# A change to a kernel

A Trainium2 kernel in raw Bass. Each change is traced through the code before it is run; then its result is given, and at the end why.

## The inputs

From the reference program:

~~~python
kernel_name = 'mk_prb_d1_jaxref_r4_4b6281'
~~~

The reference program's inputs, by name, type and shape:

~~~text
L0_attn_hidden_states: float32 [1, 2048, 512]
L0_attn_in_proj_w: float32 [2048, 512]
L0_attn_conv_w: float32 [1024, 4]
L0_attn_conv_b: float32 [1024]
L0_attn_x_proj_w: float32 [64, 1024]
L0_attn_dt_proj_w: float32 [1024, 32]
L0_attn_dt_proj_b: float32 [1024]
L0_attn_A: float32 [1024, 16]
L0_attn_D: float32 [1024]
L0_attn_out_proj_w: float32 [512, 1024]
L0_ffn_gate_w: float32 [64, 512]
L0_ffn_w_gate: float32 [64, 512, 352]
L0_ffn_w_up: float32 [64, 512, 352]
L0_ffn_w_down: float32 [64, 352, 512]
L0_ffn_sw_gate: float32 [512, 704]
L0_ffn_sw_up: float32 [512, 704]
L0_ffn_sw_down: float32 [704, 512]
~~~

## The kernel

This version passes the check below. Parts that the changes do not touch are left out, as marked.

~~~python
import concourse.bass as bass
from concourse import mybir
from concourse.alu_op_type import AluOpType as ALU
from contextlib import ExitStack
F32 = mybir.dt.float32
U32 = mybir.dt.uint32
F32R = mybir.dt.float32r
ACT = mybir.ActivationFunctionType
AX = mybir.AxisListType
T, H = 2048, 512
DI, NS = 1024, 16
TC = 512
NC = T // TC
E, CAP, I = 64, 64, 352
NP = E // 2
ROW = H + E
EPS = 1e-5
SLOTS = NC * 2 * NS
NBB, NW1, NHI = 3, 5, 3
LAT, XT, CP, CPD, N0, CT0, ST0, DT1, SLACK0, COLD, GT, C1 = 200, 30000, 24000, 3000, 60000, 22000, 66000, 5, 100, 2000, 0, 10
ORDER = (0, 1, 2, 3)
WPE, WACT, WDVE, WPOOL = 100, 100, 100, 100
NGU, NWD, NHT, NB, NH, NPX, NYO = 8, 2, 2, 3, 16, 0, 1
XS = {(c, hf): () for c in range(NC) for hf in range(2)}
T0, D0, D1 = 56000, 10000, 7250
SH0, SHD = 45000, 75000
E0, DE = 440000, 19000
CS, SCAN, NORM = 9000, 660, 18000
TABLES = {ACT.Exp: (0,), ACT.Tanh: (0, 18), ACT.Silu: (18,), ACT.Sqrt: (3,), ACT.Ln: (5,)}
class Line:
    def __init__(self, sem, slack=100):
        self.sem, self.n, self.todo, self.met, self.clock = sem, 0, [], {}, 0.0
        self.slack, self.table, self.warm = slack, None, None
    when = {}
    def wait(self, *marks):
        for sem, value in marks:
            if self.met.get(id(sem), 0) < value:
                self.met[id(sem)] = value
                self.todo.append(lambda e, s=sem, v=value: e.wait_ge(s, v))
    def do(self, name, *args, **kw):
        self.n += 1
        self.todo.append(lambda e: self.call(e, name, args, kw).then_inc(self.sem, 1))
        if name == "activation" and args[2] in TABLES and self.table not in TABLES[args[2]]:
            self.table = TABLES[args[2]][0]
            self.clock += 1280
        Line.when[id(self.sem), self.n] = self.clock + LAT
        return (self.sem, self.n)
    @staticmethod
# ... lines 49 to 80 left out
    def run(self, e):
        for f in self.todo:
            f(e)
class Port:
    clock = 0.0
    def __init__(self, sem):
        self.sem, self.n = sem, 0
    def start(self, line, f, kb):
        self.n += 16
        line.todo.append(lambda e: f(e).then_inc(self.sem, 16))
        Port.clock = max(Port.clock, line.clock + 1300) + kb * 1024 / 350
        Line.when[id(self.sem), self.n] = Port.clock + 700
        return (self.sem, self.n)
    def load(self, line, out, in_, kb, **kw):
        return self.start(line, lambda e: e.dma_start(out, in_, **kw), kb)
    def gather(self, line, out, in_, idx, kb):
        return self.start(line, lambda e: e.indirect_dma_start(
            out, None, in_, bass.IndirectOffsetOnAxis(ap=idx, axis=0)), kb)
    def scatter_add(self, line, out, in_, idx, kb):
        return self.start(line, lambda e: e.indirect_dma_start(
            out, bass.IndirectOffsetOnAxis(ap=idx, axis=0), in_, None, compute_op=ALU.add), 2 * kb)
class Slot:
    def __init__(self, ap, port=None):
        self.ap, self.port, self.free, self.busy = ap, port, [], False
    def release(self, *marks):
        self.free, self.busy = list(marks), False
class Plan:
    def __init__(self):
        self.marks, self.tasks, self.later, self.now = {}, [], [], 0.0
    def add(self, due, gen, lead=20000, after=()):
        self.later.append((due, len(self.later) + len(self.tasks), gen, lead, after))
    def begin(self):
        for t in list(self.later):
            due, n, gen, lead, after = t
            if due - lead <= self.now and all(k in self.marks for k in after):
                self.later.remove(t)
                self.step([due, n, gen, None], None)
    def step(self, t, got):
        try:
            t[3] = t[2].send(got)
        except StopIteration:
            return
        if len(t[3]) > 4:
            t[0] = t[3][4]
        if t not in self.tasks:
            self.tasks.append(t)
            self.tasks.sort(key=lambda t: t[:2])
    def ready(self, marks):
        return max([Line.when[id(s), v] for s, v in marks], default=0.0)
# ... lines 130 to 149 left out
        return min(best.values(), key=lambda b: b[0]) if best else None
# ... lines 151 to 176 left out
def moe_mamba(nc, x, in_w, conv_w, conv_b, x_w, dt_w, dt_b, A, D, out_w,
              gate_w, w_gate, w_up, w_down, s_up, s_down, ident, fold, down_iota, slot_iota, out):
    tab = nc.dram_tensor("tab", [T + CAP, ROW], F32, kind="Internal").ap()
    bc_d = nc.dram_tensor("bc_d", [NC, 2 * NS, TC], F32, kind="Internal").ap()
    xn_d = nc.dram_tensor("xn_d", [NC, 128, 8 * TC], F32, kind="Internal").ap()
    dtw2_d = nc.dram_tensor("dtw2_d", [2, 96, 512], F32, kind="Internal").ap()
    inw_d, sup_d, gtw_d, xw_d, dtw_d, ow_d, sd_d = (
        nc.dram_tensor(name, w.shape, F32, kind="Internal").ap() for name, w in (
# ... lines 185 to 188 left out
    with ctx:
        SIZE = 53120 - 9 * TC - (NW1 + NHI) * 512
        arena = ctx.enter_context(nc.sbuf_tensor("arena", [128, SIZE], F32))
        xn2 = ctx.enter_context(nc.sbuf_tensor("xn2", [128, 8 * TC], F32R))
        ring = ctx.enter_context(nc.sbuf_tensor("ring", [128, NW1 * 512], F32R))
        first = ctx.enter_context(nc.sbuf_tensor("first", [128, NHI * 512], F32R))
        ts = ctx.enter_context(nc.sbuf_tensor("ts", [128, TC], F32R))
        idx = ctx.enter_context(nc.sbuf_tensor("idx", [128, NP], U32))
        idx_odd = ctx.enter_context(nc.sbuf_tensor("idx_odd", [CAP, NP], U32))
        banks = [ctx.enter_context(nc.psum_tensor(f"bank{i}", [128, 512], F32)) for i in range(8)]
        used = [0]
        def room(words):
            used[0] += words
            assert used[0] <= SIZE, used[0]
            return arena[:, used[0] - words:used[0]]
        def sem(name):
            return ctx.enter_context(nc.semaphore(name))
        def port(name):
            return Port(sem(name))
        pe, act, dve, pool = (Line(sem(n), w) for n, w in (
            ("s_pe", WPE), ("s_act", WACT), ("s_dve", WDVE), ("s_pool", WPOOL)))
        pe.warm = 0
        sp = Line(sem("s_sp"))
        plan = Plan()
        marks, add = plan.marks, plan.add
        idn = room(128)
        A_sb, D_sb = room(8 * NS), room(8)
        cw, cb, dtb = room(32), room(8), room(8)
        cwh, cbh = room(32), room(8)
        ssm, fold_sb = room(TC), room(128)
        CT = [room(4 * NS) for _ in range(2)]
        state = room(8 * NS)
        halo = room(8 * 3)
        xt = [room(8 * TC) for _ in range(2)]
        dt, u = room(8 * TC), room(8 * TC)
        acc = [room(4 * TC) for _ in range(2)]
        bh = room((2 * NB + NH) * TC)
        b = [bh[:, i * 2 * TC:(i + 1) * 2 * TC] for i in range(NB)]
        h = [bh[:, (2 * NB + i) * TC:(2 * NB + i + 1) * TC] for i in range(NH)]
        xs = [h[i - 4] if i >= 4 else None for i in range(16)]
        bb = [Slot(room(TC), port(f"p_bb{i}")) for i in range(NBB)]
        w1 = [Slot(ring[:, i * 512:(i + 1) * 512], port(f"p_w1{i}")) for i in range(NW1)]
        w1_1 = [Slot(first[:, i * 512:(i + 1) * 512]) for i in range(NHI)]
        xp = [Slot(room(515)) for _ in range(2)]
        th = [Slot(room(512), port(f"p_th{i}")) for i in range(3)]
        px = [Slot(room(2 * TC)) for _ in range(NPX)]
        f_at = used[0]
        gu = [Slot(room(I), port(f"p_gu{i}")) for i in range(NGU)]
        wd = [Slot(room(2 * H), port(f"p_wd{i}")) for i in range(NWD)]
        xg = Slot(room(ROW), port("p_xg"))
        xgT = Slot(room(512))
        mact, mactT = Slot(room(384)), Slot(room(384))
        yo = [Slot(room(H)) for _ in range(NYO)]
        wc = [Slot(room(1)) for _ in range(2)]
        f_end = used[0]
        f = [f_at]
        def early(words):
            f[0] += words
            assert f[0] <= f_end
            return arena[:, f[0] - words:f[0]]
        sact = early(6 * TC)
        down, key = early(T // 2), early(T // 2)
# ... lines 251 to 255 left out
        dA = [Slot(banks[i]) for i in range(2)]
        hT = [Slot(banks[2 + i]) for i in range(NHT)]
        work = [Slot(banks[2 + NHT + i]) for i in range(6 - NHT)]
        chain = Slot(None)
        p_chain = port("p_chain")
        def blk4(ap):
            return ap.rearrange("p (k n) -> p k n", k=4)
        def tiles(d, c, o):
            return d[c * TC:(c + 1) * TC, o * 128:(o + 1) * 128].rearrange("(k p) e -> p k e", p=128)
        stores = []
        def stored(name, mark):
            marks[name] = mark
            stores.append(mark)
            return mark
        def slot_time(n):
            return T0 + (n * D0 if n < 32 else 32 * D0 + (n - 32) * D1)
        def const(name, dst, src, kb):
            marks[name] = port(f"c_{name}").load(sp, dst, src, kb)
        xtile = [Slot(xt[1][:, i * TC:(i + 1) * TC], port(f"p_xt{i}")) for i in range(4)]
        def load_tile(i):
            s = xtile[i % 4]
            marks["x", i] = s.port.load(sp, s.ap, x[i * 128:(i + 1) * 128, :], 256)
        for i in range(4):
            xtile[i].busy = True
            load_tile(i)
            if i == 1:
                const("ident", idn, ident, 64)
        const("cw", cw, conv_w, 16)
        const("cb", cb, conv_b, 4)
        marks["halo0"] = pool.do("memset", halo, 0.0)
        for s in th:
            s.free = [pool.do("memset", s.ap, 0.0)]
        marks["ssm0"] = pool.do("memset", ssm, 0.0)
        marks["sact0"] = pool.do("memset", sact, 0.0)
        marks["k64"] = pool.do("memset", k64, 0.0)
        marks["lg_d"] = pool.do("memset", lg_d, 1.0e30)
        pool.clock = 9000.0
        def more_x():
            for i in range(4, 16):
                yield sp, 60, [], []
                marks["xs", i] = port(f"p_xs{i}").load(sp, xs[i], x[i * 128:(i + 1) * 128, :], 256)
        def load_x(i):
            yield sp, 60, [("xs", 15)], [xtile[i % 4]]
            load_tile(i)
        def constants():
            yield sp, 60, [], []
            const("dtb", dtb, dt_b, 4)
            const("A", A_sb, A, 64)
            const("fold", fold_sb, fold, 64)
            const("D", D_sb, D, 4)
            const("siota", siota[0:64, :], slot_iota.to_broadcast([64, 64]), 16)
            yield sp, 60, [("xs", 15)], []
            const("down", down[0:64, :], down_iota.to_broadcast([64, T // 2]), 256)
            yield sp, 60, ["sact0"], []
            stored("tab0", port("p_zt").load(sp, tab[T:T + CAP, :], sact[0:64, 0:ROW], 144))
            stored("acc0", port("p_za").load(sp, out[T:T + CAP, :], sact[0:64, 0:H], 128))
        def half_taps():
            yield dve, 150, ["cw", "cb"], []
            dve.do("tensor_scalar", cwh, cw, 0.5, None, ALU.mult)
            marks["cwh"] = dve.do("tensor_scalar", cbh, cb, 0.5, None, ALU.mult)
        def copy_weights(name, dst, src, kb):
            yield sp, 60, [], []
            stored(("copy", name), port("p_copy" + "_".join(map(str, name))).load(sp, dst, src, kb))
        asked, part1 = [], {}
        pe_begin = (pe.sem, 0)
        def ask(src, name, words=512):
            k = len(asked)
            asked.append((src, name, words))
            marks["ask", k] = pe_begin
            return k
        def ask2(src, name):
            k = ask(src, name)
            add(-1e7 + k, in_parts(k), 1e9)
            return k
        def load_w1():
            for k in range(N_W1):
                yield sp, 0, [("ask", k)], [], 0
                src, name, words = asked[k]
                s, = yield sp, 60, [("copy", name)], [w1[k % NW1]], 0
                n = 96 if name[0] == "dt2" else 128
                marks["w1", k] = s.port.load(sp, s.ap[0:n, 0:words].bitcast(F32), src, words / 2)
        def w1_of(k):
            return w1[k % NW1]
        def plain(k):
            return w1_of(k).ap.bitcast(F32)
        Line.when[id(pe.sem), 0] = 0.0
        def in_parts(k):
            s, = yield act, 520, [("w1", k)], [w1_1]
            part1[k] = s
            marks["part1", k] = act.do("activation", s.ap, plain(k), ACT.Copy)
            yield pool, 1220, [("part1", k)], []
            marks["part2", k] = pool.do("tensor_tensor", w1_of(k).ap, plain(k), s.ap.bitcast(F32), ALU.subtract)
        def product(bk, k, go=True):
# ... lines 349 to 362 left out
        def measure(lo, hi):
            for i in range(lo, hi):
                yield dve, 790, [("xs" if lo else "x", i)], []
                m = dve.do("bn_stats", bst[:, i * 6:(i + 1) * 6], xs[i] if lo else xtile[i].ap)
                dve.wait(m)
                marks["mean", i] = dve.do("bn_aggr", mv2[:, i, :], bst[:, i * 6:(i + 1) * 6])
# ... lines 369 to 421 left out
        def store_norm(i):
            yield sp, 60, [("xn", i), ("xT_pe", i)], []
            m = stored(("tab", i), port(f"p_tab{i}").load(
                sp, tab[i * 128:(i + 1) * 128, 0:H], xtile[i % 4].ap, 256))
            xtile[i % 4].release(marks["xT_pe", i], m)
        def store_first():
            yield sp, 60, [("xT", k) for k in range(4)], []
            m = stored("xn0_st", port("p_xn0").load(sp, xn_d[0], xn2[:, :].bitcast(F32), 2048))
            for k in range(4):
                marks["xn_st", k] = m
        SESSIONS = ((0, "conv", "route", "up"), (1, "conv", "route", "up"), (2, "route", "up"),
                    (3, "route", "up"), (0, "gate"), (2, "conv"), (1, "gate"), (3, "conv"),
                    (2, "gate"), (3, "gate"))
        def in_xn2(what, g):
            q = [i for i, (chunk, *users) in enumerate(SESSIONS) if chunk == g and what in users][0]
            return [("xn2", q)] if q else [("xT", k) for k in range(4)]
        def users(q):
            g, *whats = SESSIONS[q]
            return ([("conv_pe", g, j) for j in range(8)] if "conv" in whats else []) + (
                [("gate_pe", g, j) for j in range(8)] if "gate" in whats else []) + (
                [("up_pe", g, i) for i in range(6)] if "up" in whats else []) + (
                [("route_pe", g)] if "route" in whats else [])
        def load_xn2():
            p_xn2 = port("p_xn2")
            for q in range(1, len(SESSIONS)):
                g = SESSIONS[q][0]
                yield sp, 60, users(q - 1) + [("xn_st", g * 4 + k) for k in range(4)] + (
                    ["xn0_st"] if q == 1 else []), []
                marks["xn2", q] = p_xn2.load(sp, xn2[:, :].bitcast(F32), xn_d[g], 2048)
        def route(g, first, before):
# ... lines 452 to 489 left out
            yield dve, 1000, [("e", g)] + ([] if first else [("scores", before)]), []
            m = dve.do("tensor_reduce", sm, e4, axis=AX.X, op=ALU.add)
            dve.wait(m)
            m = dve.do("reciprocal", rc, sm)
            dve.wait(m)
            m = dve.do("tensor_scalar", rc, rc, 0.5, None, ALU.mult)
            dve.wait(m)
            m = dve.do("tensor_tensor", e4, e4, rc.unsqueeze(2).to_broadcast([128, 4, 64]), ALU.mult)
            marks["half", g] = m
            yield sp, 60, [("half", g)], []
            stored(("scores", g), port(f"p_sc{g}").load(
                sp, tab[g * TC:(g + 1) * TC, H:ROW].rearrange("(k p) e -> p k e", p=128), e4, 128))
            bk, = yield pe, 440, [("mask", g)], [work]
            for k in range(4):
                m = pe.do("transpose", bk.ap[0:64, k * 128:(k + 1) * 128], r4[:, k, 0:64], idn)
            marks["mask_pe", g] = m
            yield dve, 600, [("mask_pe", g), "down"], []
            at = slice(g % 2 * TC, (g % 2 + 1) * TC)
            m = dve.do("tensor_tensor", key[half, at], bk.ap[0:64, :], down[0:64, at], ALU.mult)
            bk.release(m)
            marks["key", g] = m
        def dispatch():
            names = [("key", g) for g in range(NC)] + ["k64"]
            for r in range(CAP // 8):
                top = kall[:, r * 8:(r + 1) * 8]
                yield dve, 1130, names, []
                marks["top", r] = dve.do("max", top, key)
                yield dve, 1130, [("top", r)], []
                m = marks["rest", r] = dve.do("match_replace", key, top, key, 0.0)
                names = [("rest", r)]
            yield dve, 6000, names, []
            both = kboth[0:64, :]
            dve.do("tensor_copy", both[:, 0:64], kall[0:64, :])
            m = dve.do("tensor_scalar", both[:, 64:128], kall[64:128, :], -0.5 * T, 0.0, ALU.add, ALU.max)
            for r in range(CAP // 8):
                top = k64[0:64, r * 8:(r + 1) * 8]
                dve.wait(m)
                m = dve.do("max", top, both)
                dve.wait(m)
                m = dve.do("match_replace", both, top, both, 0.0)
            marks["best"] = m
            names = ["best"]
            kf, kt = k64[0:64, 0:64], k64[0:64, 64:128]
            yield dve, 800, names + ["siota"], []
            dve.do("stt", zslot[0:64, :], kf, 0.0, siota[0:64, :], ALU.is_equal, ALU.mult)
            m = dve.do("tensor_scalar", kt, kf, -1.0, float(T), ALU.mult, ALU.add)
            dve.wait(m)
            m = dve.do("tensor_tensor", kf, kt, zslot[0:64, :], ALU.add)
            dve.wait(m)
            marks["ids"] = dve.do("tensor_copy", kt, kf)
            bk, = yield pe, 110, ["ids"], [work]
            marks["ids_pe"] = pe.do("transpose", bk.ap[:, 0:128], k64, idn)
            yield dve, 300, ["ids_pe"], []
            a = bk.ap[:, 0:64].rearrange("p (i t) -> p i t", t=2)
            dve.do("tensor_copy", idx[0:64, :], a[0:64, :, 0])
            dve.do("tensor_copy", idx[64:128, :], a[64:128, :, 1])
            m = dve.do("tensor_copy", idx_odd[:, :], a[0:64, :, 1])
            bk.release(m)
            marks["idx"] = m
# ... lines 549 to 587 left out
        def xproj(c):
            kw = ask(xw_d, ("x",))
            bk, t = yield pe, 860, [("w1", kw), ("xt", c, 0), ("xt", c, 1)], [work, th]
            for j in range(0, 8, 2):
                if j:
                    yield pe, 860, [("xt", c, j), ("xt", c, j + 1)], []
                for q in range(2):
                    m = pe.do("matmul", bk.ap[q * 64:(q + 1) * 64, :], plain(kw)[:, (j + q) * 64:(j + q + 1) * 64],
                              xt[c % 2][:, (j + q) * TC:(j + q + 1) * TC], start=j == 0, stop=j == 6)
            w1_of(kw).release(m)
            marks["xproj_pe", c] = m
            yield act, 480, [("xproj_pe", c)], []
            m = marks["halves", c] = act.do("activation", t.ap, bk.ap[:, :], ACT.Copy)
            bk.release(m)
            bk, = yield pe, 860, [("halves", c), "fold"], [work]
            m = marks["fold_pe", c] = pe.do("matmul", bk.ap[:, :], fold_sb, t.ap, start=True, stop=True)
            t.release(m)
            yield act, 480, [("fold_pe", c)] + ([("dt_pe", c - 1, 7)] if c else []), []
            marks["ts1", c] = act.do("activation", ts[0:96, :], bk.ap[0:96, :], ACT.Copy)
            yield dve, 610, [("ts1", c)], []
            marks["ts", c] = dve.do("tensor_tensor", ts[32:64, :], bk.ap[32:64, :], ts[32:64, :].bitcast(F32),
                                    ALU.subtract)
            yield act, 480, [("fold_pe", c), "ssm0"] + ([("bc", c - 1), ("CT_pe", c - 1)] if c else []), []
            m = marks["ssm", c] = act.do("activation", ssm[96:128, :], bk.ap[96:128, :], ACT.Copy)
            bk.release(marks["ts", c], m)
        def store_bc(c):
            yield sp, 60, [("ssm", c)], []
            stored(("bc", c), port(f"p_bc{c}").load(sp, bc_d[c], ssm[96:128, :], 64))
        def turn_C(c):
            bk, = yield pe, 440, [("ssm", c)], [work]
            for k in range(4):
                m = pe.do("transpose", bk.ap[:, k * 128:(k + 1) * 128], ssm[:, k * 128:(k + 1) * 128], idn)
            marks["CT_pe", c] = m
            yield act, 250, [("CT_pe", c)] + ([] if c < 2 else [
                ("acc", c - 2, hf, tb) for hf in range(2) for tb in range(4)]), []
            m = act.do("activation", blk4(CT[c % 2]), blk4(bk.ap[:, :])[:, :, 112:128], ACT.Copy)
            bk.release(m)
            marks["CT", c] = m
        def dt_parts(hf, k):
            s, = yield act, 520, [("w1", k)], [w1_1]
            marks["part1", k] = act.do("activation", s.ap[0:96, :], plain(k)[0:96, :], ACT.Copy)
            yield pool, 1400, [("part1", k)], []
            pool.wait((pool.sem, pool.n))
            m = marks["part2", k] = pool.do("tensor_tensor", s.ap[64:96, :], plain(k)[64:96, :],
                                            s.ap[64:96, :].bitcast(F32), ALU.subtract)
            pool.wait(m)
            w1_of(k).release(m)
            part1[k] = s
            yield sp, 60, [("part2", k)], []
            marks["dt_st", hf] = m = stored(("copy", ("dt2", hf)), port(f"p_dt2{hf}").load(
                sp, dtw2_d[hf], s.ap[0:96, :].bitcast(F32), 192))
        def dtproj(c, hf):
            if c:
                kw = ask(dtw2_d[hf], ("dt2", hf))
                ready, w = ("w1", kw), w1_of(kw)
            else:
                kw = ask(dtw_d[:, hf * 512:(hf + 1) * 512], ("dt",))
                add(-1e7 + kw, dt_parts(hf, kw), 1e9)
                ready = ("part2", kw)
            past, begin = [], c == hf == 0
            if c:
                n = place_of(c - 1, hf, NS - 1)
                past = [("b", 2 * n), ("b", 2 * n + 1), ("exp", 4 * n + 3)]
            for k in range(4):
                j = hf * 4 + k
                bk, = yield pe, 220, [ready, ("ts", c)], [work]
                if not c:
                    w = part1[kw]
                m = pe.do("matmul", bk.ap[:, :], w.ap[0:96, k * 128:(k + 1) * 128], ts[0:96, :],
                          start=True, stop=True)
                marks["dt_pe", c, j] = m
                if k == 3:
                    w.release(*([m] if c else [m, marks["dt_st", hf]]))
                s = slice(j * TC, (j + 1) * TC)
                if begin:
                    yield act, 580, [("dt_pe", c, j), "dtb"], []
                    marks["v", c, j] = act.do("activation", u[:, s], bk.ap[:, :], ACT.Abs, bias=dtb[:, j:j + 1])
                    marks["relu", c, j] = (bk, s, j)
                else:
                    yield act, 1150, [("dt_pe", c, j), "dtb"] + past, []
                    act.do("activation", u[:, s], bk.ap[:, :], ACT.Abs, bias=dtb[:, j:j + 1])
                    m = act.do("activation", dt[:, s], bk.ap[:, :], ACT.Relu, bias=dtb[:, j:j + 1])
                    bk.release(m)
                    marks["v", c, j] = marks["relu", c, j] = m
            if begin:
                for k in range(4):
                    add(-1e6, softplus_first(k, *marks.pop(("relu", 0, k))), 1e9)
                return
            uh = u[:, hf * 4 * TC:(hf + 1) * 4 * TC]
            yield act, 3600, [("v", c, hf * 4 + 3)], []
            m = act.do("activation", uh, uh, ACT.Exp, scale=-1.0)
            act.wait(m)
            marks["ln", c, hf] = act.do("activation", uh, uh, ACT.Ln, bias=1.0)
            line, ns = (pool, 2450) if c else (dve, 1300)
            for k in range(4):
                j = hf * 4 + k
                s = slice(j * TC, (j + 1) * TC)
                yield line, ns, [("ln", c, hf), ("relu", c, j), ("xt", c, j)], []
                m = line.do("tensor_tensor", dt[:, s], dt[:, s], u[:, s], ALU.add)
                marks["dt", c, j] = m
                line.wait(m)
                marks["u", c, j] = line.do("tensor_tensor", u[:, s], dt[:, s], xt[c % 2][:, s], ALU.mult)
# ... lines 690 to 703 left out
        def post(c, hf, k):
            j = hf * 4 + k
            by, = yield pe, 440, [("acc", c, hf, tb) for tb in range(4)], [work]
            for tb in range(4):
                m = pe.do("transpose", by.ap[:, tb * 128:(tb + 1) * 128],
                          acc[hf][:, tb * TC + k * 128:tb * TC + (k + 1) * 128], idn)
            marks["acc_free", c, hf, k] = m
            xj = xt[c % 2][:, j * TC:(j + 1) * TC]
            yield dve, 670, [("acc_free", c, hf, k), "D", ("u", c, j), ("xproj_pe", c)], []
            m = dve.do("stt", xj, xj, D_sb[:, j:j + 1], by.ap[:, :], ALU.mult, ALU.add)
            by.release(m)
            marks["sum", c, j] = m
# ... lines 716 to 730 left out
        def add_out(bk, t, dst, name, names):
            yield act, 480, [name], []
            m = marks["sb", name] = act.do("activation", t.ap, bk.ap[:, :], ACT.Copy)
            bk.release(m)
            yield pool, 1000, [("sb", name)] + names, [chain]
            m = stored(("added", name), p_chain.load(
                pool, dst, t.ap if len(dst.shape) == 2 else blk4(t.ap), 512, accum_op=ALU.add))
            chain.release(m)
            t.release(m)
# ... lines 740 to 767 left out
        def drain_last(c, tb, bk):
            t, = yield act, 0, [("last", 7, tb)], [th]
            yield from add_out(bk, t, out[c * TC + tb * 128:c * TC + (tb + 1) * 128, :], ("last", 7, tb), [
                ("init", c, o) for o in range(4)])
# ... lines 772 to 797 left out
        def shared_down(c, o):
            ka, kb = ask(sd_d[o, :, 0:512], ("down",)), ask(sd_d[o, :, 512:768], ("down",), 256)
            bk, t = yield pe, 218, [("w1", ka), ("w1", kb), ("sact", c, 0)], [work, th]
            for tb in range(4):
                for i in range(6):
                    if tb or i:
                        yield pe, 218, [("sact", c, i)], []
                    m = pe.do("matmul", bk.ap[:, tb * 128:(tb + 1) * 128],
                              sact[:, i * TC + tb * 128:i * TC + (tb + 1) * 128],
                              plain((ka, kb)[i // 4])[:, (i % 4) * 128:(i % 4 + 1) * 128],
                              start=i == 0, stop=i == 5)
            w1_of(ka).release(m)
            w1_of(kb).release(m)
            marks["down_pe", c, o] = m
            yield act, 480, [("down_pe", c, o)], []
            m = marks["down_sb", c, o] = act.do("activation", t.ap, bk.ap[:, :], ACT.Copy)
            bk.release(m)
            yield sp, 60, [("down_sb", c, o)], []
            t.release(stored(("init", c, o), t.port.load(sp, tiles(out, c, o), blk4(t.ap), 256)))
        def add_x():
            yield pool, 1000, [("init", c, o) for c in range(NC) for o in range(4)], [chain]
            m = p_chain.load(pool, out[0:T, :], x[:, :], 8192, accum_op=ALU.add,
                            max_dma_last_dim=8192)
            chain.release(stored("x_add", m))
# ... lines 822 to 825 left out
        def load_gu():
            yield sp, 0, f_done, []
            for p in range(NP):
                for n in range(16):
                    wsrc, k, q = (w_gate, w_up)[n // 8], n // 2 % 4, n % 2
                    s, = yield sp, 60, [], [gu[(p * 16 + n) % NGU]], expert_time(p) - 4000
                    marks["gu", p * 16 + n] = s.port.load(
                        sp, s.ap, wsrc[2 * p + q, k * 128:(k + 1) * 128, :], 176)
        def load_wd():
            yield sp, 0, f_done, []
            for p in range(NP):
                for k in range(3):
                    n = 128 if k < 2 else 96
                    s, = yield sp, 60, [], [wd[(p * 3 + k) % len(wd)]], expert_time(p)
                    marks["wd", p * 3 + k] = s.port.load(
                        sp, s.ap[0:n, :].rearrange("p (q n) -> p q n", q=2),
                        w_down[2 * p:2 * p + 2, k * 128:k * 128 + n, :].rearrange("q p n -> p q n"),
                        4 * n)
        def fetch(p):
            yield pool, 1000, tokens + (f_done if p == 0 else [("xg_pe", p - 1), ("wc", p - 1)]), []
            marks["xg", p] = xg.port.gather(pool, xg.ap, tab[:, :], idx[:, p:p + 1], 288)
        def first_zeros():
            yield dve, 200, f_done, []
            mact.release(dve.do("memset", mact.ap, 0.0))
            marks["mact0"] = mact.free[0]
        def expert(p):
# ... lines 852 to 910 left out
            yield act, 480, [("down", p)], []
            m = marks["yo", p] = act.do("activation", y.ap, bk.ap[:, :], ACT.Copy)
            bk.release(m)
            for q in range(2):
                yield pool, 1000, [("yo", p)] + inits, [chain]
                ix = idx_odd[:, p:p + 1] if q else idx[0:64, p:p + 1]
                m = p_chain.scatter_add(pool, out[:, :], y.ap[q * 64:(q + 1) * 64, :], ix, 128)
                chain.release(stored(("moe", p, q), m))
            y.release(m)
        def place(n):
            return n // (2 * NS), n // NS % 2, n % NS
        def place_of(c, hf, s):
            return (c * 2 + hf) * NS + s
        def load_rows():
            for n in range(SLOTS):
                c, _, s = place(n)
                sl, = yield sp, 60, [("bc", c)], [bb[n % NBB]], slot_time(n) - 12000
                marks["row", n] = sl.port.load(
                    sp, sl.ap, bc_d[c, s:s + 1, :].to_broadcast([128, TC]), 256)
        def wide(ap):
            return ap.unsqueeze(1).to_broadcast([128, 2, TC])
        def pair(ap):
            return ap.rearrange("p (k n) -> p k n", k=2)
        def make_b():
            for q in range(2 * SLOTS):
                n, r = q // 2, q % 2
                c, hf, s = place(n)
                j = hf * 4 + 2 * r
                sl = bb[n % NBB]
                line, ns = (pool, 2310) if n else (dve, 1200)
                yield (line, ns, [("row", n), ("u", c, j), ("u", c, j + 1)] + (
                    [("scan", 2 * (q - NB) + 1)] if q >= NB else []), [],
                    slot_time(n) - 6000 + r * 2000)
                m = line.do("tensor_tensor", pair(b[q % NB]), pair(u[:, j * TC:(j + 2) * TC]),
                            wide(sl.ap), ALU.mult)
                marks["b", q] = m
                if r:
                    sl.release(m)
        def by_pool():
            i = 0
            for n in range(SLOTS):
                c, hf, s = place(n)
                if s not in XS[c, hf]:
                    i += 4
                    continue
                C = [CT[c % 2][:, tb * NS + s:tb * NS + s + 1] for tb in range(4)]
                for r in range(2):
                    due, p = slot_time(n + 1) + r * 3000, None
                    for k in range(2):
                        tb, t = 2 * r + k, hT[i % NHT]
                        i += 1
                        got = yield (act, 580, [("turn", n, tb), ("CT", c)], [] if p else [px], due)
                        p = p or got[0]
                        m = act.do("activation", p.ap[:, k * TC:(k + 1) * TC], t.ap[:, :], ACT.Copy, scale=C[tb])
                        t.release(m)
                    marks["px", n, r] = m
                    yield (pool, 2310, [("px", n, r)] + [("part", hf, 2 * r + k) for k in range(2)] + [
                        ("first", c, hf, 2 * r + k) for k in range(2)], [], due + 1500)
                    a = acc[hf][:, 2 * r * TC:(2 * r + 2) * TC]
                    m = pool.do("tensor_tensor", a, a, p.ap, ALU.add)
                    p.release(m)
                    for k in range(2):
                        added(c, hf, 2 * r + k, m)
        def exps():
            for q in range(4 * SLOTS):
                n, k = q // 4, q % 4
                c, hf, s = place(n)
                j = hf * 4 + k
                d, = yield act, 620, [("dt", c, j), "A"], [dA[q % 2]], slot_time(n) + (k - 1) * 1500
                marks["exp", q] = act.do("activation", d.ap[:, :], dt[:, j * TC:(j + 1) * TC], ACT.Exp,
                                         scale=A_sb[:, j * NS + s:j * NS + s + 1])
        def scans():
            for q in range(4 * SLOTS):
                n, k = q // 4, q % 4
                c, hf, s = place(n)
                j = hf * 4 + k
                yield (dve, SCAN, [("exp", q), ("b", q // 2)] + ([("state", c - 1, hf, s)] if c else []) + (
                    [("h_free", q - NH)] if q >= NH else [("mean", i) for i in range(4, 16)]) + (
                    [("kept", (q - NH) // 4)] if NH <= q < NH + 4 * (SLOTS - 2 * NS) else []), [],
                    slot_time(n) + k * 1500)
                m = dve.do("scan", h[q % NH], dA[q % 2].ap[:, :],
                           b[q // 2 % NB][:, k % 2 * TC:(k % 2 + 1) * TC],
                           state[:, j * NS + s:j * NS + s + 1] if c else 0.0, ALU.mult, ALU.add)
                dA[q % 2].release(m)
                marks["scan", q] = m
        def keep():
            for n in range(SLOTS - 2 * NS):
                c, hf, s = place(n)
                yield act, 230, [("scan", 4 * n + 3)], [], slot_time(n + 1) - 500
                cut = 4 * n % NH == NH - 2
                for lo in ((0, 2) if cut else (0,)):
                    m = 2 if cut else 4
                    j = hf * 4 + lo
                    hq = (2 * NB + (4 * n + lo) % NH) * TC
                    m = act.do("activation",
                               state[:, j * NS:(j + m) * NS].rearrange("p (j s) -> p j s", s=NS)[:, :, s],
                               bh[:, hq:hq + m * TC].rearrange("p (j n) -> p j n", n=TC)[:, :, TC - 1], ACT.Copy)
                marks["state", c, hf, s] = marks["kept", n] = m
        def turns():
            i = 0
            for n in range(SLOTS):
                c, hf, s = place(n)
                for tb in range(4):
                    t, = yield pe, 440, [("scan", 4 * n + 3)], [hT[i % NHT]], slot_time(n + 1) + tb * 1500
                    i += 1
                    for k in range(4):
                        m = pe.do("transpose", t.ap[:, k * 128:(k + 1) * 128],
                                  h[(4 * n + k) % NH][:, tb * 128:(tb + 1) * 128], idn)
                    marks["turn", n, tb] = m
                for k in range(4):
                    marks["h_free", 4 * n + k] = m
        adds = {}
        def added(c, hf, tb, mark):
            marks["part", hf, tb] = mark
            adds[c, hf, tb] = adds.get((c, hf, tb), 0) + 1
            if adds[c, hf, tb] == NS:
                marks["acc", c, hf, tb] = mark
        def sums():
            i = 0
            for n in range(SLOTS):
# ... lines 1031 to 1033 left out
                    continue
                for tb in range(4):
                    t = hT[i % NHT]
                    i += 1
                    a = acc[hf][:, tb * TC:(tb + 1) * TC]
                    C = CT[c % 2][:, tb * NS + s:tb * NS + s + 1]
                    due = slot_time(n + 1) + tb * 1500 + 500
                    if s == 0:
                        yield act, 580, [("turn", n, tb), ("CT", c)] + (
                            [("acc_free", c - 1, hf, k) for k in range(4)] if c else []), [], due
                        m = act.do("activation", a, t.ap[:, :], ACT.Copy, scale=C)
                        marks["first", c, hf, tb] = m
                    else:
                        yield dve, 670, [("turn", n, tb), ("part", hf, tb)], [], due
                        m = dve.do("stt", a, t.ap[:, :], C, a, ALU.mult, ALU.add)
                    t.release(m)
                    added(c, hf, tb, m)
        def expert_time(p):
            return E0 + p * DE
        N_W1 = NC * (8 + 8 + 11 + 1 + 8 + 8 + 1 + 2)
        add(-1e6, load_w1())
        for i in range(4):
            add(50 + i, copy_weights(("in", i), inw_d[2 * i:2 * i + 2], in_w[2 * i:2 * i + 2], 512),
                after=[("w1", 1)] if i > 1 else [])
        add(22000, copy_weights(("x",), xw_d, x_w, 256), 0)
        add(22001, copy_weights(("dt",), dtw_d, dt_w, 512), 0)
        add(CP, copy_weights(("gate",), gtw_d, gate_w, 256), 0)
        for i in range(6):
            q = slice(2 * i, min(2 * i + 2, 11))
            add(CP + i * CPD, copy_weights(("up", i), sup_d[q], s_up[q], 512 if i < 5 else 256), 0)
        add(T0 + 20000, copy_weights(("down",), sd_d, s_down, 1536), 0)
        add(T0 + 60000, copy_weights(("in", 4), inw_d[8:16], in_w[8:16], 2048), 0)
# ... lines 1066 to 1070 left out
        add(-9e5, scales(0, 4), after=[("mean", 3)])
        add(T0 + 5000, scales(4, 16), 0, after=[("mean", 15), ("scan", 3)])
        add(XT, measure(4, 16), 0, after=[("xt", 0, 7)])
        for q, g in enumerate(ORDER):
            for k in range(4):
                t = N0 + (q - 1) * NORM + k * NORM / 4 if q else -8e5 + k
                if q:
                    add(t - 5000, load_x(g * 4 + k))
                add(t, norm(g * 4 + k))
                add(t + 5000 if q else 17000 + k, store_norm(g * 4 + k), 20000 if q else 0)
        add(ST0, store_first(), 0)
        add(7000, load_xn2())
        add(SH0 + 4 * SHD, add_x())
        for j in range(8):
            add(1000 + j, conv(0, j), after=["ident"])
        for c in range(NC):
            if c:
                t = slot_time(32 * (c - 1) + (C1 if c == 1 else 7))
                for j in range(8):
                    add(t + j * CS, conv(c, j), after=in_xn2("conv", c) + (
                        [("out_pe", c - 2, o) for o in range(4)] if c > 1 else [
                            (w, i) for w in ("xn_st", "tab") for i in range(16)]))
            t = slot_time(32 * (c - 1) + 22) if c else 2000
            add(t, xproj(c), after=[("xt", c, j) for j in range(8)] if c else [])
            add(t + 1, store_bc(c), after=[("ssm", c)])
            add(t + 2, turn_C(c), after=[("ssm", c)] if c else [("dt_pe", 0, 3)])
            add(t + 3 if c == 0 else slot_time(32 * c - 14), dtproj(c, 0), after=[
                ("ssm", c), ("scan", 4 * (32 * c - NS) + 1)] if c else [])
            add(slot_time(32 * c) - 5000 if c else slot_time(DT1), dtproj(c, 1), 20000 if c else 0, after=[
                ("ssm", c), ("scan", 4 * (32 * c - 1) + 3)] if c else [("u", 0, 3)])
            for hf in range(2):
                n = 32 * c + 16 * hf + 16
                for k in range(4):
                    add(slot_time(n + 1) + k * 1000, post(c, hf, k), after=[("scan", 4 * (n - 2))])
                    add(slot_time(n + 1) + GT + k * 4000, gate(c, hf * 4 + k), after=[
                        ("scan", 4 * (n - 2))] + in_xn2("gate", c))
            if c < NC - 1:
                for o in range(4):
                    add(slot_time(32 * c + 35) + o * 8000, outproj(c, o),
                        after=[("y", c, j) for j in range(8)])
            else:
                for o in range(4):
                    add(slot_time(32 * c + 19) + o * 8000, outproj(c, o, range(4)),
                        after=[("y", c, j) for j in range(4)])
                add(slot_time(32 * c + 35), outproj_last(c), after=[("y", c, 4)])
        order = ORDER
        for q, g in enumerate(order):
            before = order[q - 1] if q else None
            add(SH0 + q * SHD, route(g, q == 0, before), after=in_xn2("route", g) + (
                [("key", before)] if q else []))
            t = SH0 + q * SHD
            for i in range(6):
                add(t + i * SHD / 9, shared_up(g, i, before), after=in_xn2("up", g) + (
                    [("down_pe", before, o) for o in range(4)] if q else []))
            for o in range(4):
                add(t + (6 + o * 0.75) * SHD / 9, shared_down(g, o), after=[("sact", g, i) for i in range(6)])
        add(T0 + 60000, dispatch(), after=[("key", g) for g in range(NC)])
        add(E0 - 30000, load_gu(), after=f_done)
        add(E0 - 30000, load_wd(), after=f_done)
        add(E0 - 30000, first_zeros(), after=f_done)
        for p in range(NP):
            add(expert_time(p) - 6000, fetch(p), after=f_done if p == 0 else [("wc", p - 1)])
            add(expert_time(p), expert(p), lead=4000, after=f_done if p == 0 else [("gu_pe", p - 1, 1)])
        add(0, load_rows(), after=[("bc", 0)])
        for gen in (make_b(), by_pool(), exps(), scans(), keep(), turns(), sums()):
            add(0, gen, after=[("bc", 0)])
        plan.run()
        sp.wait(*stores)
        with nc.Block() as block:
            @block.sync
            def _(e):
                sp.run(e)
            @block.tensor
            def _(e):
                pe.run(e)
            @block.scalar
            def _(e):
                act.run(e)
            @block.vector
            def _(e):
                dve.run(e)
            @block.gpsimd
            def _(e):
                pool.run(e)
def layout(inputs):
# ... lines 1156 to 1164 left out
    dt_w[:96] = np.tile(g[a + "dt_proj_w"].T, (3, 1))
    eye = np.eye(32, dtype=np.float32)
    fold = np.block([[eye, eye, eye, 0 * eye], [0 * eye, 0 * eye, 0 * eye, eye]] * 2)
    def per_channel(w, n):
        return w.reshape(8, 128, n).transpose(1, 0, 2).reshape(128, 8 * n)
# ... lines 1170 to 1192 left out
def kernel(**inputs):
    import concourse.bacc as bacc
    from concourse.bass_utils import run_bass_kernel_spmd
    nc = bacc.Bacc("TRN2", target_bir_lowering=False, num_devices=1)
    arrays = layout(inputs)
    aps = {k: nc.dram_tensor(k, v.shape, mybir.dt.from_np(v.dtype), kind="ExternalInput").ap()
           for k, v in arrays.items()}
    out = nc.dram_tensor("out", [T + CAP, H], F32, kind="ExternalOutput").ap()
    moe_mamba(nc, out=out, **aps)
    r = run_bass_kernel_spmd(nc, [arrays], core_ids=[0])
    return r.results[0]["out"][:T].reshape(1, T, H)
~~~

## The check

Each version is built for the chip and then run in the instruction-level simulator with its race detector on. The run must end, and the outputs must be finite and agree with the reference within bounds. A version can fail by a data race, a semaphore race, a deadlock, NaN or inf, wrong values, a read of memory that it has not written, or a refusal by the build. The simulator fills memory that was never written with NaN and refuses most reads of bytes that still belong to an earlier tile.

## Change 1, to the kernel above

~~~diff
--- before.py
+++ after.py
@@ -17,15 +17,15 @@
 EPS = 1e-5
 SLOTS = NC * 2 * NS
 NBB, NW1, NHI = 3, 5, 3
-LAT, XT, CP, CPD, N0, CT0, ST0, DT1, SLACK0, COLD, GT, C1 = 200, 30000, 24000, 3000, 60000, 22000, 66000, 5, 100, 2000, 0, 10
+LAT, XT, CP, CPD, N0, CT0, ST0, DT1, SLACK0, COLD, GT, C1, BOOST, DSP, DSPD = 250, 30000, 24000, 3000, 75000, 22000, 66000, 6, 100, 2000, 0, 10, 0, 280000, 7000
 ORDER = (0, 1, 2, 3)
 WPE, WACT, WDVE, WPOOL = 100, 100, 100, 100
-NGU, NWD, NHT, NB, NH, NPX, NYO = 8, 2, 2, 3, 16, 0, 1
+NGU, NWD, NHT, NB, NH, NPX, NYO = 8, 2, 2, 3, 16, 0, 2
 XS = {(c, hf): () for c in range(NC) for hf in range(2)}
-T0, D0, D1 = 56000, 10000, 7250
-SH0, SHD = 45000, 75000
-E0, DE = 440000, 19000
-CS, SCAN, NORM = 9000, 660, 18000
+T0, D0, D1 = 55000, 8000, 8250
+SH0, SHD = 40000, 70000
+E0, DE = 400000, 22000
+CS, SCAN, NORM = 10000, 660, 22000
 TABLES = {ACT.Exp: (0,), ACT.Tanh: (0, 18), ACT.Silu: (18,), ACT.Sqrt: (3,), ACT.Ln: (5,)}
 class Line:
     def __init__(self, sem, slack=100):
@@ -215,7 +215,7 @@
         A_sb, D_sb = room(8 * NS), room(8)
         cw, cb, dtb = room(32), room(8), room(8)
         cwh, cbh = room(32), room(8)
-        ssm, fold_sb = room(TC), room(128)
+        fold_sb = room(128)
         CT = [room(4 * NS) for _ in range(2)]
         state = room(8 * NS)
         halo = room(8 * 3)
@@ -285,7 +285,6 @@
         marks["halo0"] = pool.do("memset", halo, 0.0)
         for s in th:
             s.free = [pool.do("memset", s.ap, 0.0)]
-        marks["ssm0"] = pool.do("memset", ssm, 0.0)
         marks["sact0"] = pool.do("memset", sact, 0.0)
         marks["k64"] = pool.do("memset", k64, 0.0)
         marks["lg_d"] = pool.do("memset", lg_d, 1.0e30)
@@ -512,7 +511,7 @@
             names = [("key", g) for g in range(NC)] + ["k64"]
             for r in range(CAP // 8):
                 top = kall[:, r * 8:(r + 1) * 8]
-                yield dve, 1130, names, []
+                yield dve, 1130, names, [], DSP + r * DSPD
                 marks["top", r] = dve.do("max", top, key)
                 yield dve, 1130, [("top", r)], []
                 m = marks["rest", r] = dve.do("match_replace", key, top, key, 0.0)
@@ -607,17 +606,16 @@
             yield dve, 610, [("ts1", c)], []
             marks["ts", c] = dve.do("tensor_tensor", ts[32:64, :], bk.ap[32:64, :], ts[32:64, :].bitcast(F32),
                                     ALU.subtract)
-            yield act, 480, [("fold_pe", c), "ssm0"] + ([("bc", c - 1), ("CT_pe", c - 1)] if c else []), []
-            m = marks["ssm", c] = act.do("activation", ssm[96:128, :], bk.ap[96:128, :], ACT.Copy)
+            sm, = yield act, 480, [("fold_pe", c)], [th]
+            m = marks["ssm", c] = act.do("activation", sm.ap, bk.ap[:, :], ACT.Copy)
             bk.release(marks["ts", c], m)
-        def store_bc(c):
             yield sp, 60, [("ssm", c)], []
-            stored(("bc", c), port(f"p_bc{c}").load(sp, bc_d[c], ssm[96:128, :], 64))
-        def turn_C(c):
-            bk, = yield pe, 440, [("ssm", c)], [work]
+            m = stored(("bc", c), sm.port.load(sp, bc_d[c], sm.ap[96:128, :], 64))
+            bk, = yield pe, 440, [("ssm", c)] + ([] if c else [("dt_pe", 0, 3)]), [work]
             for k in range(4):
-                m = pe.do("transpose", bk.ap[:, k * 128:(k + 1) * 128], ssm[:, k * 128:(k + 1) * 128], idn)
-            marks["CT_pe", c] = m
+                n = pe.do("transpose", bk.ap[:, k * 128:(k + 1) * 128], sm.ap[:, k * 128:(k + 1) * 128], idn)
+            marks["CT_pe", c] = n
+            sm.release(m, n)
             yield act, 250, [("CT_pe", c)] + ([] if c < 2 else [
                 ("acc", c - 2, hf, tb) for hf in range(2) for tb in range(4)]), []
             m = act.do("activation", blk4(CT[c % 2]), blk4(bk.ap[:, :])[:, :, 112:128], ACT.Copy)
@@ -927,6 +925,8 @@
                 sl, = yield sp, 60, [("bc", c)], [bb[n % NBB]], slot_time(n) - 12000
                 marks["row", n] = sl.port.load(
                     sp, sl.ap, bc_d[c, s:s + 1, :].to_broadcast([128, TC]), 256)
+        def chain_time(n):
+            return slot_time(n) - BOOST
         def wide(ap):
             return ap.unsqueeze(1).to_broadcast([128, 2, TC])
         def pair(ap):
@@ -940,7 +940,7 @@
                 line, ns = (pool, 2310) if n else (dve, 1200)
                 yield (line, ns, [("row", n), ("u", c, j), ("u", c, j + 1)] + (
                     [("scan", 2 * (q - NB) + 1)] if q >= NB else []), [],
-                    slot_time(n) - 6000 + r * 2000)
+                    chain_time(n) - 6000 + r * 2000)
                 m = line.do("tensor_tensor", pair(b[q % NB]), pair(u[:, j * TC:(j + 2) * TC]),
                             wide(sl.ap), ALU.mult)
                 marks["b", q] = m
@@ -955,7 +955,7 @@
                     continue
                 C = [CT[c % 2][:, tb * NS + s:tb * NS + s + 1] for tb in range(4)]
                 for r in range(2):
-                    due, p = slot_time(n + 1) + r * 3000, None
+                    due, p = chain_time(n + 1) + r * 3000, None
                     for k in range(2):
                         tb, t = 2 * r + k, hT[i % NHT]
                         i += 1
@@ -976,7 +976,7 @@
                 n, k = q // 4, q % 4
                 c, hf, s = place(n)
                 j = hf * 4 + k
-                d, = yield act, 620, [("dt", c, j), "A"], [dA[q % 2]], slot_time(n) + (k - 1) * 1500
+                d, = yield act, 620, [("dt", c, j), "A"], [dA[q % 2]], chain_time(n) + (k - 1) * 1500
                 marks["exp", q] = act.do("activation", d.ap[:, :], dt[:, j * TC:(j + 1) * TC], ACT.Exp,
                                          scale=A_sb[:, j * NS + s:j * NS + s + 1])
         def scans():
@@ -987,7 +987,7 @@
                 yield (dve, SCAN, [("exp", q), ("b", q // 2)] + ([("state", c - 1, hf, s)] if c else []) + (
                     [("h_free", q - NH)] if q >= NH else [("mean", i) for i in range(4, 16)]) + (
                     [("kept", (q - NH) // 4)] if NH <= q < NH + 4 * (SLOTS - 2 * NS) else []), [],
-                    slot_time(n) + k * 1500)
+                    chain_time(n) + k * 1500)
                 m = dve.do("scan", h[q % NH], dA[q % 2].ap[:, :],
                            b[q // 2 % NB][:, k % 2 * TC:(k % 2 + 1) * TC],
                            state[:, j * NS + s:j * NS + s + 1] if c else 0.0, ALU.mult, ALU.add)
@@ -996,7 +996,7 @@
         def keep():
             for n in range(SLOTS - 2 * NS):
                 c, hf, s = place(n)
-                yield act, 230, [("scan", 4 * n + 3)], [], slot_time(n + 1) - 500
+                yield act, 230, [("scan", 4 * n + 3)], [], chain_time(n + 1) - 500
                 cut = 4 * n % NH == NH - 2
                 for lo in ((0, 2) if cut else (0,)):
                     m = 2 if cut else 4
@@ -1011,7 +1011,7 @@
             for n in range(SLOTS):
                 c, hf, s = place(n)
                 for tb in range(4):
-                    t, = yield pe, 440, [("scan", 4 * n + 3)], [hT[i % NHT]], slot_time(n + 1) + tb * 1500
+                    t, = yield pe, 440, [("scan", 4 * n + 3)], [hT[i % NHT]], chain_time(n + 1) + tb * 1500
                     i += 1
                     for k in range(4):
                         m = pe.do("transpose", t.ap[:, k * 128:(k + 1) * 128],
@@ -1037,7 +1037,7 @@
                     i += 1
                     a = acc[hf][:, tb * TC:(tb + 1) * TC]
                     C = CT[c % 2][:, tb * NS + s:tb * NS + s + 1]
-                    due = slot_time(n + 1) + tb * 1500 + 500
+                    due = chain_time(n + 1) + tb * 1500 + 500
                     if s == 0:
                         yield act, 580, [("turn", n, tb), ("CT", c)] + (
                             [("acc_free", c - 1, hf, k) for k in range(4)] if c else []), [], due
@@ -1092,8 +1092,6 @@
                             (w, i) for w in ("xn_st", "tab") for i in range(16)]))
             t = slot_time(32 * (c - 1) + 22) if c else 2000
             add(t, xproj(c), after=[("xt", c, j) for j in range(8)] if c else [])
-            add(t + 1, store_bc(c), after=[("ssm", c)])
-            add(t + 2, turn_C(c), after=[("ssm", c)] if c else [("dt_pe", 0, 3)])
             add(t + 3 if c == 0 else slot_time(32 * c - 14), dtproj(c, 0), after=[
                 ("ssm", c), ("scan", 4 * (32 * c - NS) + 1)] if c else [])
             add(slot_time(32 * c) - 5000 if c else slot_time(DT1), dtproj(c, 1), 20000 if c else 0, after=[
@@ -1124,7 +1122,7 @@
                     [("down_pe", before, o) for o in range(4)] if q else []))
             for o in range(4):
                 add(t + (6 + o * 0.75) * SHD / 9, shared_down(g, o), after=[("sact", g, i) for i in range(6)])
-        add(T0 + 60000, dispatch(), after=[("key", g) for g in range(NC)])
+        add(DSP, dispatch(), after=[("key", g) for g in range(NC)])
         add(E0 - 30000, load_gu(), after=f_done)
         add(E0 - 30000, load_wd(), after=f_done)
         add(E0 - 30000, first_zeros(), after=f_done)
~~~

### Trace

1. The diff in order.
- Constants: `LAT` 200→250, `N0`, `DT1` 5→6, `T0, D0, D1`, `SH0, SHD`, `E0, DE`, `CS`, `NORM`; new `BOOST = 0`, `DSP = 280000`, `DSPD = 7000`; `NYO` 1→2.
- `ssm` loses its `room(TC)`, and its memset and mark `ssm0` go.
- `dispatch`: each `max` yield gets a due time.
- `xproj`: the ssm copy goes to a `th` slot `sm`, is 128 partitions wide, and the bodies of `store_bc` and `turn_C` move inside. The store uses `sm.port`.
- `chain_time(n)` replaces `slot_time(n)` in `make_b`, `by_pool`, `exps`, `scans`, `keep`, `turns` and `sums`.
- The two `add` lines for `store_bc` and `turn_C` go, and `dispatch` is added at `DSP`.

2. Space. `room(TC)` gave 512 words back, and the second `yo` slot takes `room(H)` = 512 words. The sum in `used[0]` is unchanged, so `assert used[0] <= SIZE` holds as before. The window from `f_at` to `f_end` grows by 512 words, so `assert f[0] <= f_end` gets easier. The last word sits at the same place.

3. Names. `ssm` survives only as the mark `("ssm", c)`. `ssm0` and `store_bc` are read nowhere else in the printed lines. `NYO` sizes `yo`. The expert's acquire is left out, but the printed end does `y.release(m)` with m the second scatter mark. The first scatter passes through `chain`, so the second is issued after pool waited for the first. Two slots need nothing more. `BOOST` is 0, so `chain_time(n) == slot_time(n)`: no order changes there.

4. Contents of `sm`. Is all of it written before the transposes read 128 partitions? `fold_pe` writes `bk.ap[:, :]` from a [128,128] `fold_sb` and a 512-column `t.ap`, one bank, `start=True`. `act.do("activation", sm.ap, bk.ap[:, :], ACT.Copy)` then writes 128 x 512. Previously partitions 0 to 95 were zeros; now they hold finite projections. Each transpose moves partition p to column p, and `blk4(bk.ap[:, :])[:, :, 112:128]` takes only columns 112 to 127, which come from partitions 112 to 127. C is unchanged. B and C rows are `sm.ap[96:128, :]` into `bc_d[c]` of [32, 512]; shapes agree. The memset of `ssm` is not needed.

5. Slot life of `sm`. Acquiring `[th]` on `act` makes act wait for the slot's free marks. The first contents are pool memsets, then holders' last reads. The slot used for `t` was released by `fold_pe`, which act waits on in any case. Readers of `sm` are the store m and the transposes n, and `sm.release(m, n)` names both; n is the last of four transposes, which complete in order on TensorE. The next writer waits for both. The removed waits `("bc", c-1)` and `("CT_pe", c-1)` protected the single buffer; the slot's free list replaces them.

6. Semaphore of the port. Can two DMAs be in flight on a `th` port? `shared_down` also uses `t.port`. Its DMA waits for `down_sb`, which follows `down_pe`, whose acquire waited for the slot's marks, including m when the slot last served xproj. Conversely the xproj store follows act's copy, which waited for the earlier store's full 16. So increments of a port form a chain: 16, then 32, and so on. `load_rows` waits with `wait_ge` for the value that `("bc", c)` recorded; a later increment can only start after that value was reached. The final `sp.wait(*stores)` keeps the largest value per semaphore. Closed by `self.n += 16` plus the release marks.

7. Reads of the fold bank. ts1: act reads 0:96, then DVE waits for ts1 and reads `bk.ap[32:64, :]`. The next act copy yields with only `("fold_pe", c)` and `[th]`, and reads `bk.ap[:, :]`. Before, it read 96:128, another quadrant than DVE's. Now act and DVE may read quadrant 1 of one bank at the same time, and nothing orders them. The Trainium skill's PSUM page says that on silicon two engines in one bank and quadrant collide, reads against reads included. As a data race it is read with read: no value depends on the order. The bank's next user waits for both through `bk.release(marks["ts", c], m)`. Whether the check reports a read pair is not shown; a detector of ordering hazards needs a write. This stays open as the main risk.

8. `ts` itself. Act writes `ts[0:96, :]` after `("dt_pe", c - 1, 7)`; unchanged. The `sm` copy touches `ts` nowhere.

9. Deadlock at c = 0. After the store, pe waits for the mark `("dt_pe", 0, 3)` while `sm` holds one of three `th` slots and no bank. `dtproj(0, 0)` starts after `("ssm", 0)`, which is set before that yield. It takes the four work banks for k = 0 to 3; `dt_pe 0,3` is then set, and the banks come back through `softplus_first` (left out). The old `turn_C(0)` waited for the same mark and needed the same kind of bank. The `w1` slot was released before. No cycle shows.

10. Deadlock later. For c = 1, `sm` waits only for a work bank; for c = 2 the CT bank waits for `("acc", 0, hf, tb)`, but `sm` was already released before that yield. Other `th` holders: `add_out` holds t until `chain` and its `("init", c, o)` names, and `shared_down` takes `[work, th]` together. For c = 0, outproj is due at `slot_time(35)` = 55000 + 256000 + 24750 = 335750, while shared work of all groups is due by 40000 + 280000 = 320000. `add_out` therefore finds its inits. Gate, conv and outproj bodies are left out, so their full holding pattern cannot be counted.

11. Retiming. The due numbers only change emission order; every wait comes from marks. `dispatch` at 280000 still needs all `("key", g)`; group 3's route is due at 250000. Its last max is due at 280000 + 7 x 7000 = 329000, before `E0 - 30000` = 370000, and the loads carry `after=f_done`. `h_free`, `kept` and `state` names are untouched. `choose` and `run` are left out, so a stuck plan cannot be excluded from the printed lines, but no printed dependency turned around.

12. Legality. A copy of 128 x 512 F32 from PSUM to SBUF on ScalarE, fp32 transposes from SBUF by TensorE into a bank, and an SP DMA from SBUF to DRAM are all allowed forms. `sm.ap[96:128, :]` starts at a quadrant.

13. Weighing. No unordered pair with a write was found, space is even, and C and B come out the same. The riskiest new access is act's read of `bk.ap[:, :]` beside DVE's read of `bk.ap[32:64, :]`; for values it is closed by `bk.release(marks["ts", c], m)`, but as a bank conflict it would be B if read pairs are reported. A planning deadlock from the new use of `th` is second. The forecast is a pass, with that reservation.

Verdict before the run: it passes the check (chance of passing: 70 in 100).

### Result

The version failed with a data race.

~~~text
PsumBankConflict: PSUM bank conflict (core 0): DVE READ(bank6) and the earlier Activation READ(bank6) both use PSUM bank 6, partitions 32-63, and nothing orders them: the earlier instruction is Activation instruction #61 and engine DVE is only synchronized with Activation instructions through #60.
Prior Instruction I-9295 : ACT Activation wait:S[s_dve]>=48 out=[dt.float32@arena_set+35582:[[44416, 128], [1, 512]]] in=[dt.float32@bank6_set:[[512, 128], [1, 512]], 0, 1, 0] func=ActivationFunctionType.Copy  update:S[s_act]++1
Current Instruction I-11720 : DVE TensorTensor wait:S[s_act]>=60 out=[dt.float32r@ts_set+16384:[[512, 32], [1, 512]]] in=[dt.float32@bank6_set+16384:[[512, 32], [1, 512]], dt.float32@ts_set+16384:[[512, 32], [1, 512]]] op=AluOpType.subtract  update:S[s_dve]++1
~~~

## Trying a fix

Step 7 found it. Activation #61 is the widened `sm` copy and #60 is `ts1`, the last one the DVE subtract waits for; both read bank 6, partitions 32-63. The copy must wait for `("ts", c)`; no other printed pair has this slip.

~~~diff
--- before.py
+++ after.py
@@ -607,5 +607,5 @@
             marks["ts", c] = dve.do("tensor_tensor", ts[32:64, :], bk.ap[32:64, :], ts[32:64, :].bitcast(F32),
                                     ALU.subtract)
-            sm, = yield act, 480, [("fold_pe", c)], [th]
+            sm, = yield act, 480, [("fold_pe", c), ("ts", c)], [th]
             m = marks["ssm", c] = act.do("activation", sm.ap, bk.ap[:, :], ACT.Copy)
             bk.release(marks["ts", c], m)
~~~

DVE reads the bank after `ts1`, and Activation reads it again only after `("ts", c)`, so the pair is ordered. The subtract needs nothing from the `sm` copy, so no cycle arises, and space is unchanged. The added wait can shift the planned order. What remains is a hidden fault in the retiming, the shared `th` ports or the left-out lines; a pass is more likely. Chance of passing: 82 in 100.

The patched version passed the check.

The pass confirms that the wait for `("ts", c)` closes the reported pair; it does not show the timing on a chip, where the patched version was not run. The patch cures the fault and keeps the widened copy, but gives up the overlap of the two reads. "The copy must wait" is too strong: reading only `bk.ap[96:128, :]`, as before the change, would also keep the engines in separate quadrants.

## Why change 1 failed

The message supplies the checker's rule: two reads by different engines of one bank and partition range need an order. The Trainium skill's PSUM page gives the chip's rule per bank and quadrant, reads against reads included. Before the change only the separate quadrants protected these lines.

On a chip, reads that overlap in time raise `PSUM_COLLISION`, status 1004, and mostly return wrong data, by the same page.

The trace in hindsight. Step 7 found the exact pair and both quoted reads, then went wrong in weighing it: it left the pair open only as a risk, because "a detector of ordering hazards needs a write" was assumed, with no line or page behind it. The same step had just cited that the chip treats two reads in one bank and quadrant as a collision, and the check builds for that chip.

Step 13 repeats the error by counting only pairs "with a write" as faults found, so a certain missing edge became a reservation. Step 7's remark that "no value depends on the order" is true of either order, but it does not cover reads that overlap in time. Step 13's remark that `bk.release` closes the pair "for values" is false for a chip, because colliding reads can return wrong data. That release orders only the bank's next user.

The counts in steps 2, 10 and 11 hold on recount: the 512 words exchanged, `slot_time(35)` = 335750, and the last `max` due at 329000. Step 9 says that `dtproj(0, 0)` starts after `("ssm", 0)`, which is false: its `after` list is empty when `c` is 0, and its first matmul needs `("ts", 0)`. That mark is also set before the yield that waits for `("dt_pe", 0, 3)`, so the slip hides no cycle. The second suspicion, a deadlock over `th`, did not occur: the patched version keeps the same `[th]` acquire and passed.

To carry over. When a change widens the partitions of a PSUM read, list every other engine that reads or writes that bank and require either a wait or a separate 32-partition quadrant, counting read against read as a conflict.
